# A change to a kernel

A Trainium2 kernel in raw Bass. Each change is traced through the code before it is run; then its result is given, and at the end why.

## The inputs

From the reference program:

~~~python
kernel_name = 'mk_gnn_resnorm_d1_gnn_r8_718a2d'
~~~

The reference program's inputs, by name, type and shape:

~~~text
x: float32 [6250, 64]
src: int32 [206250]
dst: int32 [206250]
edge_attr_64: float32 [206250, 64]
L0_gnn_Wq: float32 [3, 64, 64]
L0_gnn_bq: float32 [3, 64]
L0_gnn_Wk: float32 [3, 64, 64]
L0_gnn_bk: float32 [3, 64]
L0_gnn_Wv: float32 [3, 64, 64]
L0_gnn_bv: float32 [3, 64]
L0_gnn_We: float32 [3, 64, 64]
L0_gnn_Ws: float32 [3, 64, 64]
L0_gnn_bs: float32 [3, 64]
L0_gnn_ln_gamma: float32 [2, 64]
L0_gnn_ln_beta: float32 [2, 64]
~~~

## The kernel

This version passes the check below. Parts that the changes do not touch are left out, as marked.

~~~python
from contextlib import ExitStack
import concourse.bass as bass
from concourse import mybir
F32 = mybir.dt.float32
BF16 = mybir.dt.bfloat16
I32 = mybir.dt.int32
ALU = mybir.AluOpType
ACT = mybir.ActivationFunctionType
AX = mybir.AxisListType
N, E, D, L = 6250, 206250, 64, 3
P = 128
T = 13
EC = T * P
SLOTS = 4
GROUPS = -(-E // (EC * SLOTS))
C = GROUPS * SLOTS
W = 64
NWIN = -(-N // W)
U0B = 4
U0N = -(-(N + W) // (U0B * P))
NP = U0N * U0B * P
PAD_DST = 1 << 20
F2 = 2 * D
UC = F2 + 1
FP = 3 * D
UW = UC + D
SC = UC + 1
UPITCH = 160
BIG = 3.0e38
M_INIT = -1.5e38
LN_EPS = 1e-5
FORCE_GENERAL = 0
def gnn_kernel(nc, x, xT, src, dst, edge, w_qT, w_ke, w_sk, w_ve, w_vec, out, x_table, u_table):
    with ExitStack() as ctx:
        def sb(name, shape, dt=F32):
            return ctx.enter_context(nc.sbuf_tensor(name, shape, dt))
        def ps(name, shape, dt=F32):
            return ctx.enter_context(nc.psum_tensor(name, shape, dt))
        def sem(name):
            return ctx.enter_context(nc.semaphore(name))
        dst_i = sb("dst_i", [P, (C + 1) * T], I32)
# ... lines 42 to 73 left out
        u_win = [sb(f"u_win{s}", [P, UW]) for s in range(SLOTS)]
        x0 = [sb(f"x0{s}", [W, D]) for s in range(SLOTS)]
# ... lines 76 to 115 left out
        shift = sb("shift", [W, 1])
        big = sb("big", [P, max(U0N * U0B * UW, NWIN * SC)])
        u0_out = big[:, 0:U0N * U0B * UW].rearrange("p (b f) -> p b f", f=UW)
        all_flat = big[0:W, 0:NWIN * SC]
        all_state = all_flat.rearrange("p (w f) -> p w f", f=SC)
        u_ps = ps("u_ps", [P, 6, 512])
        neT_ps = u_ps[:, 5, :].bitcast(BF16).rearrange("p (j e) -> p j e", e=P)
        max_ps = ps("max_ps", [P, 512])
        agg_ps = ps("agg_ps", [P, 512])
        cmT = max_ps[0:W, 0:P]
        m_bc = max_ps[:, P:P + W]
# ... lines 127 to 132 left out
        def u_slot(t):
            return u_ps[:, t // 3, (t % 3) * UPITCH:(t % 3) * UPITCH + UC]
# ... lines 135 to 150 left out
        u0_copied = sem("u0_copied")
        x_stored = sem("x_stored")
        u_stored = sem("u_stored")
        out_stored = sem("out_stored")
        layer_stored = sem("layer_stored")
        layer_w = sem("layer_w")
        edge_loaded = [sem(f"edge_loaded{s}") for s in range(SLOTS)]
        rows_loaded = [sem(f"rows_loaded{s}") for s in range(SLOTS)]
        uwin_loaded = [sem(f"uwin_loaded{s}") for s in range(SLOTS)]
        x0_loaded = [sem(f"x0_loaded{s}") for s in range(SLOTS)]
        idx_ready = sem("idx_ready")
        rel_ready = sem("rel_ready")
# ... lines 163 to 186 left out
        sums_copied = sem("sums_copied")
        merged = sem("merged")
        aggT_done = sem("aggT_done")
        aggT_ready = sem("aggT_ready")
        dpos_ready = sem("dpos_ready")
        dinv_ready = sem("dinv_ready")
        some_ready = sem("some_ready")
        skip_ready = sem("skip_ready")
        o_done = sem("o_done")
        xo_ready = sem("xo_ready")
# ... lines 197 to 201 left out
        xn_ready = sem("xn_ready")
        xnew_ready = sem("xnew_ready")
        xnT_done = sem("xnT_done")
        xnT_ready = sem("xnT_ready")
        uo_done = sem("uo_done")
        uo_ready = sem("uo_ready")
        mx_ready = sem("mx_ready")
        mneg_ready = sem("mneg_ready")
        ex_ready = sem("ex_ready")
        lse_ready = sem("lse_ready")
        shift_ready = sem("shift_ready")
        logp_ready = sem("logp_ready")
        res_bns = sem("res_bns")
        res_mv = sem("res_mv")
        res_lnv = sem("res_lnv")
        res_rstd = sem("res_rstd")
        res_ready = sem("res_ready")
        sp_mark = sem("sp_mark")
        pool_mark = sem("pool_mark")
        pe_mark = sem("pe_mark")
        dve_mark = sem("dve_mark")
        win_free = sem("win_free")
        win_landed = sem("win_landed")
        win_loaded = sem("win_loaded")
        rows_stored = sem("rows_stored")
        rows_kept = sem("rows_kept")
        window_merged = sem("window_merged")
        state_set = sem("state_set")
        state_got = sem("state_got")
        N_WEIGHTS = 6
        STEPS = C * NWIN + NWIN
        block = ctx.enter_context(nc.Block())
        def rows(table, row):
            return table[bass.ds(row, W), :]
        @block.sync
        def _(sp):
            sp.dma_start(src_l[:, 0:C * T], src).then_inc(src_loaded, 16)
            sp.dma_start(dst_i[:], dst).then_inc(dst_loaded, 16)
            sp.dma_start(qT_sb[:], w_qT).then_inc(weights_loaded, 16)
            sp.dma_start(ke_sb[:], w_ke).then_inc(weights_loaded, 16)
            sp.dma_start(g_all[:, :, UC:UW], w_sk).then_inc(weights_loaded, 16)
            sp.dma_start(xT1[0:D, :], xT).then_inc(weights_loaded, 16)
            sp.dma_start(ve_all[:], w_ve).then_inc(weights_loaded, 16)
            sp.dma_start(vec_all[:], w_vec).then_inc(weights_loaded, 16)
            def load_edges(c, s):
                e = edge[bass.ds(c, 1), :, :].rearrange("a p (t d) -> (a p) t d", d=D)
                sp.dma_start(feat[s][:, :, D:F2], e).then_inc(edge_loaded[s], 16)
            def load(l, c, s, last):
                node = sp.value_load(dst_i[0:1, bass.ds(c * T, 1)], min_val=0, max_val=N - 1)
                load_edges(c, s)
                for h in range(2):
                    sp.dma_start(u_win[s][h * W:(h + 1) * W, :], rows(u_table, l * NP + node)).then_inc(uwin_loaded[s], 16)
                if last:
                    sp.dma_start(x0[s][:], rows(x, node)).then_inc(x0_loaded[s], 16)
            def store(l, c, s, last):
                node = sp.value_load(dst_i[0:1, bass.ds(c * T, 1)], min_val=0, max_val=N - 1)
                if last:
                    c1 = sp.snap(c + 1)
                    sp.wait_ge(res_ready, c1)
                    sp.dma_start(rows(out, node), xnew[s][:]).then_inc(out_stored, 16)
                    sp.wait_ge(out_stored, 16 * c1)
                else:
                    n = sp.snap(l * C + c)
                    x_row = sp.snap(l * NP + node)
                    u_row = sp.snap((l + 1) * NP + node)
                    sp.wait_ge(uo_ready, n + 1)
                    sp.dma_start(rows(x_table, x_row), xnew[s][:]).then_inc(x_stored, 16)
                    sp.dma_start(rows(u_table, u_row), u_out[s][:]).then_inc(u_stored, 16)
                    sp.wait_ge(x_stored, 16 * (n + 1))
                    sp.wait_ge(u_stored, 16 * (n + 1 + U0N))
                sp.sem_inc(sp_mark, 1)
            def sorted_layer(l, last):
                for s in range(SLOTS):
                    load(l, s, s, last)
                with sp.Fori(1, GROUPS) as g:
                    for s in range(SLOTS):
                        store(l, (g - 1) * SLOTS + s, s, last)
                        load(l, g * SLOTS + s, s, last)
                for s in range(SLOTS):
                    store(l, C - SLOTS + s, s, last)
                sp.sem_inc(layer_stored, 1)
            def load_window(row, j):
                sp.wait_ge(win_free, j + 1)
                sp.sem_inc(sp_mark, 1)
                for h in range(2):
                    sp.dma_start(u_win[0][h * W:(h + 1) * W, :], rows(u_table, row)).then_inc(win_landed, 16)
                sp.wait_ge(win_landed, 32)
                sp.sem_clear(win_landed)
                sp.sem_inc(win_loaded, 1)
            def general_layer(l, last):
                with sp.Fori(0, GROUPS) as g:
                    for s in range(SLOTS):
                        c = sp.snap(g * SLOTS + s)
                        load_edges(c, s)
                        with sp.Fori(0, NWIN) as w:
                            load_window(l * NP + w * W, l * STEPS + c * NWIN + w)
                with sp.Fori(0, NWIN) as w:
                    n = sp.snap(l * NWIN + w)
                    row = sp.snap(w * W)
                    if last:
                        sp.dma_start(x0[0][:], rows(x, row)).then_inc(rows_stored, 16)
                        sp.wait_ge(rows_stored, 16)
                        sp.sem_clear(rows_stored)
                    load_window(l * NP + row, l * STEPS + C * NWIN + w)
                    if last:
                        sp.wait_ge(res_ready, w + 1)
                        sp.dma_start(rows(out, row), xnew[0][:]).then_inc(rows_stored, 16)
                        sp.wait_ge(rows_stored, 16)
                    else:
                        x_row = sp.snap(l * NP + row)
                        u_row = sp.snap((l + 1) * NP + row)
                        sp.wait_ge(uo_ready, n + 1)
                        sp.dma_start(rows(x_table, x_row), xnew[0][:]).then_inc(rows_stored, 16)
                        sp.dma_start(rows(u_table, u_row), u_out[0][:]).then_inc(rows_stored, 16)
                        sp.wait_ge(rows_stored, 32)
                    sp.sem_clear(rows_stored)
                    sp.sem_inc(rows_kept, 1)
                sp.sem_inc(layer_stored, 1)
            for i in range(U0N):
                sp.wait_ge(u0_copied, i + 1)
                r = u_table[i * U0B * P:(i + 1) * U0B * P, :].rearrange("(b p) f -> p b f", p=P)
                sp.dma_start(r, u0_out[:, i * U0B:(i + 1) * U0B, :]).then_inc(u_stored, 16)
            for l in range(L - 1):
                sp.dma_start(x_table[l * NP:(l + 1) * NP, :], x).then_inc(x_filled, 16)
            sp.wait_ge(u_stored, 16 * U0N)
            sp.wait_ge(x_filled, 16 * (L - 1))
            sp.wait_ge(flag_ready, 1)
            general = sp.value_load(flag_i[:], min_val=0, max_val=1)
            with sp.If(general):
                with sp.Fori(0, L - 1) as l:
                    general_layer(l, False)
                general_layer(L - 1, True)
            with sp.Else():
                with sp.Fori(0, L - 1) as l:
                    sorted_layer(l, False)
                sorted_layer(L - 1, True)
                sp.wait_ge(out_stored, 16 * C)
                sp.wait_ge(x_stored, 16 * (L - 1) * C)
                sp.wait_ge(u_stored, 16 * ((L - 1) * C + U0N))
        @block.gpsimd
        def _(pool):
            nc.gpsimd.iota(iota_i[:], pattern=[[1, P]], base=0, channel_multiplier=0).then_inc(iota_ready, 1)
            nc.gpsimd.iota(diag_i[:], pattern=[[1, P]], base=0, channel_multiplier=-1).then_inc(iota_ready, 1)
            def gather(table, n1, s):
                pool.wait_ge(idx_ready, n1)
                pool.sem_inc(pool_mark, 1)
                for t in range(T):
                    nc.gpsimd.indirect_dma_start(
                        feat[s][:, t, 0:D], None, table, bass.IndirectOffsetOnAxis(idx[s][:, t:t + 1], 0),
                    ).then_inc(rows_loaded[s], 16)
            def layer(table, l):
                for s in range(SLOTS):
                    gather(table, l * C + s + 1, s)
                with pool.Fori(1, GROUPS) as g:
                    for s in range(SLOTS):
                        n1 = pool.snap((l * C + s + 1) + g * SLOTS)
                        pool.wait_ge(merged, n1 - SLOTS)
                        gather(table, n1, s)
            layer(x, 0)
# ... lines 361 to 364 left out
        def _(act):
            nc.scalar.preload_act_table_set("natural_log_exp_and_others")
            for l in range(L):
                act.wait_ge(g_mm, l + 1)
                act.wait_ge(weights_loaded, 16 * N_WEIGHTS)
                nc.scalar.activation(g_all[:, l, 0:UC], u_ps[0:D + 1, l, 0:UC], ACT.Copy, scale=D ** -0.5).then_inc(g_ready, 1)
            for i in range(U0N):
                act.wait_ge(u0_mm, i + 1)
                for h in range(2):
# ... lines 374 to 376 left out
            def mask_rows(n1):
                act.wait_ge(neT_done, n1)
                for half in (slice(0, W), slice(W, P)):
                    nc.scalar.activation(mT_by[half, 0, 0:(T + 1) // 2, :], neT_ps[0:W, 0:(T + 1) // 2, :], ACT.Copy,
                                         scale=-1.0, bias=1.0)
                    ins = nc.scalar.activation(mT_by[half, 1, 0:T // 2, :], neT_ps[W:P, 0:T // 2, :], ACT.Copy,
                                               scale=-1.0, bias=1.0)
                ins.then_inc(mT_ready, 1)
            def u_high(s):
                nc.scalar.copy(u_parts[:, 0:UC], u_win[s][:, 0:UC]).then_inc(high_ready, 1)
            def u_middle(n1):
                act.wait_ge(rest_ready, n1)
                nc.scalar.copy(u_parts[W:P, 0:UC], u_rest[W:P, :])
                nc.scalar.copy(u_mid[:], u_rest[0:W, :]).then_inc(mid_ready, 1)
            def copy_sums(k, n1):
                act.wait_ge(agg_done, n1)
                nc.scalar.copy(state[k][0:W, 0:UC], agg).then_inc(sums_copied, 1)
            def factor(m, n1):
                act.wait_ge(mdif_ready, n1)
                nc.scalar.activation(m_fac[0:m, :], m_dif[0:m, :], ACT.Exp).then_inc(mfac_ready, 1)
            def exponentials(n1):
                act.wait_ge(shifted, n1)
                nc.scalar.activation(prob[:], score[:], ACT.Exp).then_inc(prob_ready, 1)
            def copy_aggT(n1):
                act.wait_ge(aggT_done, n1)
                nc.scalar.copy(aggT[:], aggT_ps).then_inc(aggT_ready, 1)
            def inverse_std(n1, mv_done, ln_done, done):
                act.wait_ge(mv_done, n1)
                nc.scalar.activation(lnv[:], mv[:, 1:2], ACT.Ln, bias=eps_t[0:W, :]).then_inc(ln_done, 1)
                act.wait_ge(ln_done, n1)
                nc.scalar.activation(rstd[:], lnv[:], ACT.Exp, scale=-0.5).then_inc(done, 1)
            def node_std(n1, c1, last):
                if last:
                    act.wait_ge(mneg_ready, c1)
                    nc.scalar.activation(ex[:], xr[:], ACT.Exp, bias=mneg[:], accum_out=esum[:]).then_inc(ex_ready, 1)
                    act.wait_ge(ex_ready, c1)
                    nc.scalar.activation(lse[:], esum[:], ACT.Ln).then_inc(lse_ready, 1)
                    inverse_std(c1, res_mv, res_lnv, res_rstd)
                else:
                    inverse_std(n1, mv_ready, lnv_ready, rstd_ready)
            def node_copies(s, n1, last):
                if not last:
                    act.wait_ge(xnT_done, n1)
                    nc.scalar.copy(xnT[0:D, :], xnT_ps).then_inc(xnT_ready, 1)
                    act.wait_ge(uo_done, n1)
                    nc.scalar.copy(u_out[s][:], uo_ps).then_inc(uo_ready, 1)
            def layer_weights(l, last):
                nc.scalar.copy(ve_cur[:], ve_all[:, bass.ds(l, 1), :].rearrange("p a d -> p (a d)"))
                ins = nc.scalar.copy(vec_cur[:], vec_all[:, bass.ds(l, 1), :].rearrange("p a d -> p (a d)"))
                if not last:
                    ins = nc.scalar.copy(g_next[:], g_all[:, bass.ds(l + 1, 1), :].rearrange("p a d -> p (a d)"))
                ins.then_inc(layer_w, 1)
            def chunk(l, c, g1, s, last, before, more2):
                n = act.snap(l * C + c)
                n1 = act.snap(n + 1)
                if before:
                    copy_sums(1 - s % 2, n)
                act.wait_ge(old_done, n1)
                nc.scalar.copy(old[:], old_ps).then_inc(old_ready, 1)
                if before:
                    copy_aggT(n)
                factor(1, n1)
                exponentials(n1)
                if more2:
                    act.wait_ge(uwin_loaded[(s + 2) % SLOTS], 32 * (g1 + 1 if s >= SLOTS - 2 else g1))
                    act.wait_ge(u_gathered, n + 2)
                    u_high((s + 2) % SLOTS)
                if before:
                    node_std(n, c, last)
                if more2:
                    mask_rows(n + 3)
                    u_middle(n + 3)
                if before:
                    node_copies((s - 1) % SLOTS, n, last)
            def sorted_layer(l, last):
                layer_weights(l, last)
                act.wait_ge(uwin_loaded[0], 32 * (l * GROUPS + 1))
                u_high(0)
                u_middle(l * C + 1)
                mask_rows(l * C + 1)
                act.wait_ge(uwin_loaded[1], 32 * (l * GROUPS + 1))
                act.wait_ge(u_gathered, l * C + 1)
                u_high(1)
                u_middle(l * C + 2)
                mask_rows(l * C + 2)
                for s in range(SLOTS):
                    chunk(l, s, l * GROUPS + 1, s, last, s > 0, True)
                with act.Fori(1, GROUPS - 1) as g:
                    g1 = act.snap(l * GROUPS + g + 1)
                    for s in range(SLOTS):
                        chunk(l, g * SLOTS + s, g1, s, last, True, True)
                for s in range(SLOTS):
                    chunk(l, C - SLOTS + s, l * GROUPS + GROUPS, s, last, True, s < SLOTS - 2)
                n = act.snap(l * C + C)
                copy_sums(1, n)
                copy_aggT(n)
                node_std(n, C, last)
                node_copies(SLOTS - 1, n, last)
            def general_layer(l, last):
                layer_weights(l, last)
                with act.Fori(0, C * NWIN) as j:
                    n1 = act.snap(l * (C * NWIN) + j + 1)
                    act.wait_ge(win_loaded, l * STEPS + j + 1)
                    u_high(0)
                    u_middle(n1)
                    mask_rows(n1)
                    factor(W, n1)
                    exponentials(n1)
                    copy_sums(0, n1)
                with act.Fori(0, NWIN) as w:
                    n1 = act.snap(l * NWIN + w + 1)
                    copy_aggT(n1)
                    node_std(n1, w + 1, last)
                    node_copies(0, n1, last)
            act.wait_ge(flag_ready, 1)
            general = act.value_load(flag_i[:], min_val=0, max_val=1)
            with act.If(general):
                with act.Fori(0, L - 1) as l:
                    general_layer(l, False)
                general_layer(L - 1, True)
            with act.Else():
                with act.Fori(0, L - 1) as l:
                    sorted_layer(l, False)
                sorted_layer(L - 1, True)
        @block.vector
        def _(dve):
# ... lines 503 to 516 left out
            for l in range(1, L):
                nc.vector.tensor_scalar(src_l[:, l * C * T:(l + 1) * C * T], src_l[:, 0:C * T], float((l - 1) * NP), None, ALU.add)
            nc.vector.tensor_copy(src_l[:, L * C * T:], src_l[:, 0:SLOTS * T])
            dve.wait_ge(dst_loaded, 16)
            nc.vector.tensor_copy(dst_f[:], dst_i[:]).then_inc(dst_ready, 1)
            dve.wait_ge(iota_ready, 2)
            nc.vector.tensor_copy(iota_n[:], iota_i[:])
            nc.vector.tensor_scalar(wbase[:], iota_i[:, 0:NWIN], float(W), None, ALU.mult)
            nc.vector.tensor_scalar(row_id[:], diag_i[:, 0:1], -1.0, None, ALU.mult)
            nc.vector.tensor_scalar(ident[:], diag_i[:], 0.0, None, ALU.is_equal)
            nc.vector.tensor_scalar(ident_b[:], diag_i[:], 0.0, None, ALU.is_equal).then_inc(const_ready, 1)
            dve.wait_ge(const_ready, 2)
            dve.wait_ge(base_mm, 1)
# ... lines 530 to 533 left out
            dve.wait_ge(test_step, 1)
            nc.vector.tensor_scalar(sel_all[:], step_b[0:W + 1, :], row_id[0:W + 1, :], None, ALU.is_equal)
            nc.vector.memset(lim[:, C - 1:C], float(W - 1))
            nc.vector.tensor_scalar(lim[:, 0:C - 1], step_b[:, 1:C], float(W - 1), None, ALU.min).then_inc(test_step, 1)
            full = dst_f[:, 0:C * T].rearrange("p (c t) -> p c t", t=T)
            nc.vector.tensor_tensor(far[:], full, base_b[:, 0:C].unsqueeze(2).to_broadcast([P, C, T]),
# ... lines 540 to 547 left out
            nc.vector.tensor_reduce(bad[:, 0:1], wide[:], AX.XY, ALU.add)
            nc.vector.tensor_scalar(lim[:], step_b[:], float(W), None, ALU.is_gt).then_inc(test_step, 1)
            nc.vector.tensor_scalar(bad[:, 2:3], base_b[:, 0:1], 0.0, float(FORCE_GENERAL), ALU.is_gt, ALU.add)
            nc.vector.tensor_scalar(bad[:, 3:4], base_b[:, C - 1:C], float(N - W), None, ALU.is_lt)
            dve.wait_ge(test_step, 7)
            nc.vector.tensor_reduce(bad[:, 1:2], lim[:], AX.X, ALU.add).then_inc(test_step, 1)
            dve.wait_ge(test_step, 8)
            nc.vector.tensor_reduce(bad_n[:], bad[:], AX.X, ALU.add).then_inc(bad_ready, 1)
            dve.wait_ge(bad_mm, 1)
            nc.vector.tensor_scalar(flag_f[:], max_ps[0:1, 256:257], 1.0, None, ALU.min).then_inc(test_step, 1)
            dve.wait_ge(test_step, 9)
            nc.vector.tensor_copy(flag_i[:], flag_f[:]).then_inc(flag_ready, 1)
            def node_mask(c, base, k, n1):
                nc.vector.tensor_scalar(rel[:], dst_f[:, bass.ds(c * T, T)], base, None, ALU.subtract).then_inc(rel_ready, 1)
                dve.wait_ge(rel_ready, n1)
                nc.vector.tensor_tensor(ne[k][:], rel[:].unsqueeze(2).to_broadcast([P, T, W]),
                                        iota_n[:, 0:W].unsqueeze(1).to_broadcast([P, T, W]), ALU.not_equal).then_inc(ne_ready, 1)
            def u_remainder(s, n1):
                dve.wait_ge(high_ready, n1)
                nc.vector.tensor_tensor(u_rest[:], u_win[s][:, 0:UC], u_parts[:, 0:UC], ALU.subtract).then_inc(rest_ready, 1)
            def u_last(n1):
                dve.wait_ge(mid_ready, n1)
                nc.vector.tensor_tensor(u_parts[0:W, UC:2 * UC], u_rest[0:W, :], u_mid[:], ALU.subtract).then_inc(parts_ready, 1)
            def scores(s, g1, n1):
                dve.wait_ge(u_gathered, n1)
                dve.wait_ge(edge_loaded[s], 16 * g1)
                dve.wait_ge(rows_loaded[s], (16 * T) * g1)
                for t in range(T):
                    ins = nc.vector.tensor_tensor_reduce(dot_out[:, t, :], feat[s][:, t, 0:UC], u_slot(t), 1.0, 0.0,
                                                         ALU.mult, ALU.add, alpha[:, t:t + 1])
                ins.then_inc(dots_done, 1)
            def maxima(k, n1):
                dve.wait_ge(dots_done, n1)
                nc.vector.scalar_tensor_tensor(score[:], ne[k][:], -BIG, alpha[:].unsqueeze(2).to_broadcast([P, T, W]),
                                               ALU.mult, ALU.add).then_inc(score_ready, 1)
                dve.wait_ge(score_ready, n1)
                nc.vector.tensor_reduce(cmax[:], score[:].rearrange("p t n -> p n t"), AX.X, ALU.max).then_inc(cmax_ready, 1)
            def subtract_max(n1):
                dve.wait_ge(m_bc_done, n1)
                nc.vector.tensor_tensor(score[:], score[:], m_bc.unsqueeze(1).to_broadcast([P, T, W]),
                                        ALU.subtract).then_inc(shifted, 1)
            def node_inverse(k, s, n1):
                nc.vector.tensor_scalar(d_pos[:], state[k][0:W, F2:UC], 1e-30, None, ALU.max).then_inc(dpos_ready, 1)
                dve.wait_ge(dpos_ready, n1)
                nc.vector.reciprocal(d_inv[:], d_pos[:]).then_inc(dinv_ready, 1)
                dve.wait_ge(dinv_ready, n1)
                nc.vector.tensor_tensor(some[:], state[k][0:W, F2:UC], d_inv[:], ALU.mult).then_inc(some_ready, 1)
                dve.wait_ge(some_ready, n1)
                nc.vector.scalar_tensor_tensor(skip[:], vec_cur[:, 0:D], some[:], u_win[s][0:W, UC:UW], ALU.mult,
                                               ALU.add).then_inc(skip_ready, 1)
            def node_out(n1, c1, last):
                dve.wait_ge(o_done, n1)
                dve.wait_ge(skip_ready, n1)
                nc.vector.scalar_tensor_tensor(xo[:], o_ps, d_inv[:], skip[:], ALU.mult, ALU.add).then_inc(xo_ready, 1)
                dve.wait_ge(xo_ready, n1)
                nc.vector.tensor_scalar(xr[:], xo[:], 0.0, None, ALU.max).then_inc(xr_ready, 1)
                dve.wait_ge(xr_ready, n1)
                if last:
                    nc.vector.tensor_reduce(mx[:], xr[:], AX.X, ALU.max).then_inc(mx_ready, 1)
                    dve.wait_ge(mx_ready, c1)
                    nc.vector.tensor_scalar(mneg[:], mx[:], -1.0, None, ALU.mult).then_inc(mneg_ready, 1)
                else:
                    nc.vector.bn_stats(bns[:], xr[:]).then_inc(bns_ready, 1)
                    dve.wait_ge(bns_ready, n1)
                    dve.sem_inc(dve_mark, 1)
                    nc.vector.bn_aggr(mv[:], bns[:]).then_inc(mv_ready, 1)
            def node_norm(s, n1, c1, last, x0_here=None):
                if last:
                    dve.wait_ge(lse_ready, c1)
                    nc.vector.tensor_tensor(shift[:], mx[:], lse[:], ALU.add).then_inc(shift_ready, 1)
                    if x0_here is not None:
                        dve.wait_ge(x0_loaded[s], x0_here)
                    dve.wait_ge(shift_ready, c1)
                    nc.vector.scalar_tensor_tensor(xn[:], xr[:], shift[:], x0[s][:], ALU.subtract,
                                                   ALU.add).then_inc(logp_ready, 1)
                    dve.wait_ge(logp_ready, c1)
                    nc.vector.bn_stats(bns[:], xn[:]).then_inc(res_bns, 1)
                    dve.wait_ge(res_bns, c1)
                    dve.sem_inc(dve_mark, 1)
                    nc.vector.bn_aggr(mv[:], bns[:]).then_inc(res_mv, 1)
                    dve.wait_ge(res_rstd, c1)
                    nc.vector.tensor_scalar(xnew[s][:], xn[:], mv[:, 0:1], rstd[:], ALU.subtract, ALU.mult).then_inc(res_ready, 1)
                else:
                    dve.wait_ge(mv_ready, n1)
                    nc.vector.scalar_tensor_tensor(xn[:], xr[:], mv[:, 0:1], vec_cur[:, D:2 * D], ALU.subtract,
                                                   ALU.mult).then_inc(xn_ready, 1)
                    dve.wait_ge(rstd_ready, n1)
                    dve.wait_ge(xn_ready, n1)
                    nc.vector.scalar_tensor_tensor(xnew[s][:], xn[:], rstd[:], vec_cur[:, 2 * D:3 * D], ALU.mult,
                                                   ALU.add).then_inc(xnew_ready, 1)
            def merge(k, n1):
                dve.wait_ge(sums_copied, n1)
                dve.wait_ge(mfac_ready, n1)
                nc.vector.scalar_tensor_tensor(state[k][0:1, 0:UC], old[:, 0:UC], m_fac[0:1, :], state[k][0:1, 0:UC],
                                               ALU.mult, ALU.add).then_inc(merged, 1)
            def chunk(l, c, g1, s, last, before, more, more2):
                n = dve.snap(l * C + c)
                n1 = dve.snap(n + 1)
                k = s % 2
                ps = (s - 1) % SLOTS
                scores(s, g1, n1)
                if more:
                    u_last(n + 2)
                nc.vector.tensor_copy(idx[s][:], src_l[:, bass.ds((n + SLOTS) * T, T)]).then_inc(idx_ready, 1)
                if before:
                    dve.wait_ge(prob_ready, n)
                maxima(k, n1)
                if before:
                    merge(1 - k, n)
                nc.vector.tensor_copy(sel[:], sel_all[:, bass.ds(c, 1)]).then_inc(sel_ready, 1)
                dve.wait_ge(cmT_done, n1)
                nc.vector.tensor_reduce(cm[:], cmT, AX.X, ALU.max).then_inc(cm_ready, 1)
                if before:
                    dve.wait_ge(merged, n)
                    node_inverse(1 - k, ps, n)
                dve.wait_ge(cm_ready, n1)
                dve.wait_ge(old_ready, n1)
                nc.vector.tensor_tensor(cm[0:1, :], cm[0:1, :], old[:, UC:SC], ALU.max).then_inc(m_ready, 1)
                dve.wait_ge(m_ready, n1)
                nc.vector.tensor_scalar(diag[:], ident[0:W, 0:W], cm[:], M_INIT, ALU.mult, ALU.max).then_inc(diag_ready, 1)
                nc.vector.tensor_tensor(m_dif[0:1, :], old[:, UC:SC], cm[0:1, :], ALU.subtract).then_inc(mdif_ready, 1)
                nc.vector.tensor_scalar(state[k][0:W, UC:SC], cm[:], M_INIT, None, ALU.max)
                subtract_max(n1)
                if before:
                    node_out(n, c, last)
                if more2:
                    node_mask(c + 2, base_b[:, bass.ds(c + 2, 1)], k, n + 3)
                    u_remainder((s + 2) % SLOTS, n + 3)
                if before:
                    node_norm(ps, n, c, last, 16 * (g1 - (L - 1) * GROUPS - (s == 0)) if last else None)
            def sorted_layer(l, last):
                n0 = dve.snap(l * C)
                dve.wait_ge(layer_w, l + 1)
                node_mask(0, base_b[:, 0:1], 0, n0 + 1)
                u_remainder(0, n0 + 1)
                u_last(n0 + 1)
                node_mask(1, base_b[:, 1:2], 1, n0 + 2)
                u_remainder(1, n0 + 2)
                for s in range(SLOTS):
                    chunk(l, s, l * GROUPS + 1, s, last, s > 0, True, True)
                with dve.Fori(1, GROUPS - 1) as g:
                    g1 = dve.snap(l * GROUPS + g + 1)
                    for s in range(SLOTS):
                        chunk(l, g * SLOTS + s, g1, s, last, True, True, True)
                for s in range(SLOTS):
                    chunk(l, C - SLOTS + s, l * GROUPS + GROUPS, s, last, True, s < SLOTS - 1, s < SLOTS - 2)
                n = dve.snap(l * C + C)
                merge(1, n)
                dve.wait_ge(merged, n)
                node_inverse(1, SLOTS - 1, n)
                node_out(n, C, last)
                node_norm(SLOTS - 1, n, C, last, 16 * GROUPS if last else None)
            def general_step(l, c, g1, s, w):
                n1 = dve.snap(l * (C * NWIN) + c * NWIN + w + 1)
                m_old = all_flat[:, bass.ds(w * SC + UC, 1)]
                sums = all_flat[:, bass.ds(w * SC, UC)]
                node_mask(c, wbase[:, bass.ds(w, 1)], 0, n1)
                u_remainder(0, n1)
                u_last(n1)
                scores(s, g1, n1)
                maxima(0, n1)
                dve.wait_ge(cmT_done, n1)
                nc.vector.tensor_reduce(cm[:], cmT, AX.X, ALU.max).then_inc(cm_ready, 1)
                dve.wait_ge(cm_ready, n1)
                nc.vector.tensor_tensor(m_new[:], cm[:], m_old, ALU.max).then_inc(m_ready, 1)
                dve.wait_ge(m_ready, n1)
                nc.vector.tensor_scalar(diag[:], ident[0:W, 0:W], m_new[:], None, ALU.mult).then_inc(diag_ready, 1)
                nc.vector.tensor_tensor(m_dif[:], m_old, m_new[:], ALU.subtract).then_inc(mdif_ready, 1)
                subtract_max(n1)
                dve.wait_ge(sums_copied, n1)
                dve.wait_ge(mfac_ready, n1)
                nc.vector.scalar_tensor_tensor(sums, sums, m_fac[:], state[0][0:W, 0:UC], ALU.mult, ALU.add)
                nc.vector.tensor_copy(m_old, m_new[:]).then_inc(window_merged, 1)
                dve.wait_ge(window_merged, n1)
            def general_layer(l, last):
                dve.wait_ge(layer_w, l + 1)
                nc.vector.memset(all_flat, 0.0).then_inc(state_set, 1)
                dve.wait_ge(state_set, 2 * l + 1)
                nc.vector.memset(all_state[:, :, UC:SC], M_INIT).then_inc(state_set, 1)
                dve.wait_ge(state_set, 2 * l + 2)
                dve.sem_inc(dve_mark, 1)
                with dve.Fori(0, GROUPS) as g:
                    g1 = dve.snap(l * GROUPS + g + 1)
                    for s in range(SLOTS):
                        c = dve.snap(g * SLOTS + s)
                        with dve.Fori(0, NWIN) as w:
                            general_step(l, c, g1, s, w)
                        nc.vector.memset(m_dif[:], 0.0).then_inc(merged, 1)
                        dve.wait_ge(merged, l * C + c + 1)
                        nxt = dve.snap((l * C + c + SLOTS) * T)
                        nc.vector.tensor_copy(idx[s][:], src_l[:, bass.ds(nxt, T)]).then_inc(idx_ready, 1)
                with dve.Fori(0, NWIN) as w:
                    n1 = dve.snap(l * NWIN + w + 1)
                    nc.vector.tensor_copy(state[0][0:W, :], all_flat[:, bass.ds(w * SC, SC)]).then_inc(state_got, 1)
                    dve.wait_ge(state_got, n1)
                    dve.wait_ge(win_loaded, l * STEPS + C * NWIN + w + 1)
                    node_inverse(0, 0, n1)
                    node_out(n1, w + 1, last)
                    node_norm(0, n1, w + 1, last)
                    dve.wait_ge(rows_kept, n1)
            dve.wait_ge(flag_ready, 1)
            general = dve.value_load(flag_i[:], min_val=0, max_val=1)
            with dve.If(general):
                dve.wait_ge(u_stored, 16 * U0N)
                with dve.Fori(0, L - 1) as l:
                    general_layer(l, False)
                general_layer(L - 1, True)
            with dve.Else():
                with dve.Fori(0, L - 1) as l:
                    sorted_layer(l, False)
                sorted_layer(L - 1, True)
        @block.tensor
        def _(pe):
            pe.sem_inc(win_free, 1)
            pe.wait_ge(const_ready, 1)
            pe.wait_ge(dst_ready, 1)
            firsts = dst_f[0:1, :].rearrange("p (c t) -> p c t", t=T)[:, :, 0]
            nc.tensor.matmul(max_ps[:, 0:C + 1], ones[0:1, :], firsts, start=True, stop=True).then_inc(base_mm, 1)
            pe.wait_ge(weights_loaded, 16 * N_WEIGHTS)
            for l in range(L):
                nc.tensor.matmul(u_ps[0:D + 1, l, 0:UC], qT_sb[:, l, :], ke_sb[:, l, :], start=True, stop=True).then_inc(g_mm, 1)
            pe.wait_ge(g_ready, L)
            for i in range(U0N):
                if i >= 2:
                    pe.wait_ge(u0_copied, i - 1)
                for b in range(U0B):
                    r = (i * U0B + b) * P
                    ins = nc.tensor.matmul(u_ps[:, 2 * (i % 2) + b // 2, (b % 2) * 256:(b % 2) * 256 + UW], xT1[:, r:r + P],
                                           g_all[:, 0, :], start=True, stop=True)
                ins.then_inc(u0_mm, 1)
            pe.wait_ge(bad_ready, 1)
            pe.wait_ge(base_ready, 1)
            nc.tensor.matmul(max_ps[0:1, 256:257], bad_n[:], ones[:, 0:1], start=True, stop=True).then_inc(bad_mm, 1)
            def turn_mask(k, n1):
                pe.wait_ge(ne_ready, n1)
                for t in range(0, T, 2):
                    w = min(2, T - t) * W
                    ins = nc.tensor.transpose(neT_ps[0:w, t // 2, :], ne[k][:, t:t + w // W, :].rearrange("p t n -> p (t n)"),
                                              ident_b[:])
                ins.then_inc(neT_done, 1)
            def gather_u(n1):
                pe.wait_ge(mT_ready, n1)
                pe.wait_ge(parts_ready, n1)
                for t in range(T):
                    nc.tensor.matmul(u_slot(t), mT[:, t, :], u_parts[:, 0:UC], start=True, stop=False)
                    ins = nc.tensor.matmul(u_slot(t), mT[:, t, :], u_parts[:, UC:2 * UC], start=False, stop=True)
                ins.then_inc(u_gathered, 1)
            def turn_max(n1):
                pe.wait_ge(cmax_ready, n1)
                pe.sem_inc(pe_mark, 1)
                nc.tensor.transpose(cmT, cmax[:], ident[:]).then_inc(cmT_done, 1)
            def spread_max(n1):
                pe.wait_ge(diag_ready, n1)
                nc.tensor.matmul(m_bc, ones[0:W, :], diag[:], start=True, stop=True).then_inc(m_bc_done, 1)
            def sums(s, n1):
                pe.wait_ge(prob_ready, n1)
                for t in range(T):
                    ins = nc.tensor.matmul(agg, prob[:, t, :], feat[s][:, t, 0:UC], start=(t == 0), stop=(t == T - 1))
                ins.then_inc(agg_done, 1)
            def turn_sums(k):
                nc.tensor.transpose(aggT_ps, state[k][0:W, 0:F2], ident[0:W, 0:W]).then_inc(aggT_done, 1)
            def node_product(n1):
                pe.wait_ge(aggT_ready, n1)
                nc.tensor.matmul(o_ps, aggT[:], ve_cur[:], start=True, stop=True).then_inc(o_done, 1)
            def node_rows(s, n1):
                pe.wait_ge(xnew_ready, n1)
                pe.sem_inc(pe_mark, 1)
                nc.tensor.transpose(xnT_ps, xnew[s][:], ident[0:W, 0:W]).then_inc(xnT_done, 1)
                pe.wait_ge(xnT_ready, n1)
                nc.tensor.matmul(uo_ps, xnT[:], g_next[:], start=True, stop=True).then_inc(uo_done, 1)
            def chunk(l, c, s, last, before, more, more2):
                n = pe.snap(l * C + c)
                n1 = pe.snap(n + 1)
                k = s % 2
                turn_max(n1)
                if before:
                    pe.wait_ge(merged, n)
                    pe.sem_inc(pe_mark, 1)
                    turn_sums(1 - k)
                pe.wait_ge(sel_ready, n1)
                pe.sem_inc(pe_mark, 1)
                nc.tensor.matmul(old_ps, sel[:], state[1 - k][:], start=True, stop=True).then_inc(old_done, 1)
                spread_max(n1)
                if before:
                    node_product(n)
                if more:
                    gather_u(n + 2)
                if more2:
                    turn_mask(k, n + 3)
                if before:
                    pe.wait_ge(xo_ready, n)
                    pe.sem_inc(pe_mark, 1)
                sums(s, n1)
                if before and not last:
                    node_rows((s - 1) % SLOTS, n)
                    pe.wait_ge(uo_ready, n)
                    pe.sem_inc(pe_mark, 1)
            def sorted_layer(l, last):
                pe.wait_ge(layer_w, l + 1)
                turn_mask(0, l * C + 1)
                gather_u(l * C + 1)
                turn_mask(1, l * C + 2)
                for s in range(SLOTS):
                    chunk(l, s, s, last, s > 0, True, True)
                with pe.Fori(1, GROUPS - 1) as g:
                    for s in range(SLOTS):
                        chunk(l, g * SLOTS + s, s, last, True, True, True)
                for s in range(SLOTS):
                    chunk(l, C - SLOTS + s, s, last, True, s < SLOTS - 1, s < SLOTS - 2)
                n = pe.snap(l * C + C)
                pe.wait_ge(merged, n)
                pe.sem_inc(pe_mark, 1)
                turn_sums(1)
                node_product(n)
                if not last:
                    node_rows(SLOTS - 1, n)
                    pe.wait_ge(uo_ready, n)
            def general_layer(l, last):
                pe.wait_ge(layer_w, l + 1)
                pe.sem_inc(pe_mark, 1)
                with pe.Fori(0, GROUPS) as g:
                    for s in range(SLOTS):
                        with pe.Fori(0, NWIN) as w:
                            j = pe.snap((g * SLOTS + s) * NWIN + w)
                            n1 = pe.snap(l * (C * NWIN) + j + 1)
                            turn_mask(0, n1)
                            gather_u(n1)
                            turn_max(n1)
                            spread_max(n1)
                            sums(s, n1)
                            pe.wait_ge(window_merged, n1)
                            pe.sem_inc(win_free, 1)
                with pe.Fori(0, NWIN) as w:
                    n1 = pe.snap(l * NWIN + w + 1)
                    pe.wait_ge(state_got, n1)
                    pe.sem_inc(pe_mark, 1)
                    turn_sums(0)
                    node_product(n1)
                    if not last:
                        node_rows(0, n1)
                        pe.wait_ge(uo_ready, n1)
                    pe.wait_ge(rows_kept, n1)
                    pe.sem_inc(win_free, 1)
# ... lines 891 to 900 left out
def kernel(**inputs):
# ... lines 902 to 905 left out
    def chunked(edges, fill):
        full = np.concatenate([edges, np.full(C * EC - E, fill, edges.dtype)])
        return full.reshape(C, P, T).transpose(1, 0, 2)
# ... lines 909 to 927 left out
    aps = {k: nc.dram_tensor(k, v.shape, mybir.dt.from_np(v.dtype), kind="ExternalInput").ap() for k, v in arrays.items()}
    aps["out"] = nc.dram_tensor("out", (NP, D), F32, kind="ExternalOutput").ap()
    aps["x_table"] = nc.dram_tensor("x_table", ((L - 1) * NP, D), F32, kind="Internal").ap()
    aps["u_table"] = nc.dram_tensor("u_table", (L * NP, UW), F32, kind="Internal").ap()
# ... lines 932 to 935 left out
~~~

## The check

Each version is built for the chip and then run in the instruction-level simulator with its race detector on. The run must end, and the outputs must be finite and agree with the reference within bounds. A version can fail by a data race, a semaphore race, a deadlock, NaN or inf, wrong values, a read of memory that it has not written, or a refusal by the build. The simulator fills memory that was never written with NaN and refuses most reads of bytes that still belong to an earlier tile. The race detector takes semaphore waits and drains, with what follows from them, as order. Queue order serves between TensorE's matmuls and transposes, except in the row-tile case below; on another engine it does not order a compute instruction's write after an earlier compute instruction's read, whatever the distance. It also counts as data races, when nothing orders them, two engines on one PSUM bank and 32-partition quadrant, reads included; two matmuls from different row tiles of one tiling mode into one bank and quadrant; and two Pool instructions in which different Q7 cores both read or both write the same 16 partitions, the cores being counted from each operand's start partition. A wait on an engine's compute instruction covers its earlier compute instructions. Most reads of SBUF or PSUM bytes last written under another tensor's name are refused, padding included.

## Change 1, to the kernel above

~~~diff
--- before.py
+++ after.py
@@ -246,13 +246,21 @@
             def load_edges(c, s):
                 e = edge[bass.ds(c, 1), :, :].rearrange("a p (t d) -> (a p) t d", d=D)
                 sp.dma_start(feat[s][:, :, D:F2], e).then_inc(edge_loaded[s], 16)
-            def load(l, c, s, last):
+            def load(l, c, s, first):
                 node = sp.value_load(dst_i[0:1, bass.ds(c * T, 1)], min_val=0, max_val=N - 1)
+                u_row = sp.snap(l * NP + node)
+                if not first:
+                    free = sp.snap((l * C + c) - (SLOTS - 1))
+                    sp.wait_ge(merged, free)
+                    sp.sem_inc(sp_mark, 1)
+                    sp.wait_ge(skip_ready, free)
+                    sp.sem_inc(sp_mark, 1)
+                for h in range(2):
+                    sp.dma_start(u_win[s][h * W:(h + 1) * W, :], rows(u_table, u_row)).then_inc(uwin_loaded[s], 16)
                 load_edges(c, s)
-                for h in range(2):
-                    sp.dma_start(u_win[s][h * W:(h + 1) * W, :], rows(u_table, l * NP + node)).then_inc(uwin_loaded[s], 16)
-                if last:
-                    sp.dma_start(x0[s][:], rows(x, node)).then_inc(x0_loaded[s], 16)
+            def load_x(c, s):
+                node = sp.value_load(dst_i[0:1, bass.ds(c * T, 1)], min_val=0, max_val=N - 1)
+                sp.dma_start(x0[s][:], rows(x, node)).then_inc(x0_loaded[s], 16)
             def store(l, c, s, last):
                 node = sp.value_load(dst_i[0:1, bass.ds(c * T, 1)], min_val=0, max_val=N - 1)
                 if last:
@@ -272,11 +280,15 @@
                 sp.sem_inc(sp_mark, 1)
             def sorted_layer(l, last):
                 for s in range(SLOTS):
-                    load(l, s, s, last)
+                    load(l, s, s, True)
+                    if last:
+                        load_x(s, s)
                 with sp.Fori(1, GROUPS) as g:
                     for s in range(SLOTS):
+                        load(l, g * SLOTS + s, s, False)
                         store(l, (g - 1) * SLOTS + s, s, last)
-                        load(l, g * SLOTS + s, s, last)
+                        if last:
+                            load_x(g * SLOTS + s, s)
                 for s in range(SLOTS):
                     store(l, C - SLOTS + s, s, last)
                 sp.sem_inc(layer_stored, 1)
~~~

### Trace

1. The diff, in order.
- `load` takes `first` instead of `last`, snaps `u_row`, and unless `first` snaps `free` and waits on `merged` and `skip_ready`, each followed by an increment of `sp_mark`.
- The two `u_win[s]` DMAs now precede `load_edges(c, s)`. They touch `u_win`, `feat`, `uwin_loaded` and `edge_loaded`.
- `load_x(c, s)` is split off. It touches `x0[s]` and `x0_loaded[s]`.
- `sorted_layer` on SP: the first four loads pass `True`, with `load_x` in the last layer. In the loop `load` of chunk c moves ahead of `store` of chunk c-4, and `load_x` comes after that store.

2. Numbers. EC = 13*128 = 1664, and a group holds 6656 edges. 206250/6656 gives GROUPS = 31, so C = 124. The SP loop has g = 1..30. At g=1, s=0 it loads chunk 4 and then stores chunk 0. At g=15, s=2 it loads 62 and stores 58. At g=30, s=3 it loads 123 and stores 119.

3. Is `free` the right count? For chunk 4 of layer 0, free = 4-3 = 1. DVE increments `merged` for chunk 0 through `merge(1 - k, n)` with n = 1, in the step of chunk 1, and `node_inverse` gives `skip_ready` its first increment there. For chunk 62 free = 59, the count of chunk 58. For chunk 123 free = 120, the count of chunk 119. In layer 1 the base of 124 is added and both counters have run to 124. The counts match.

4. Can the early load overwrite `u_win[s]` while chunk c-4 reads it? There are three readers. ACT's `u_high` increments `high_ready`, for which `u_remainder` waits. `u_remainder` runs on DVE before the skip. The skip reads `u_win[s][0:W, UC:UW]` and increments `skip_ready`. The wait on `skip_ready` covers all three.

5. Can it overwrite `feat[s][:, :, D:F2]` too early? DVE's `scores` of chunk c-4 come before its merge. PE's `sums` end in `agg_done`, ACT's `copy_sums` waits for that and increments `sums_copied`, and `merge` waits for `sums_copied`. The wait on `merged` closes it. Pool's gathers write columns 0:D, disjoint from the edge DMA.

6. Do shared DMA counts mix? The new pair on `uwin_loaded[s]` is issued after `skip_ready`, which follows ACT's wait on the previous multiple of 32. `edge_loaded[s]` was waited for in `scores` of c-4, before `merged`. The Trainium skill's DMA page warns that two transfers in flight on one semaphore can meet a wait early; here the earlier count was already consumed. The two halves of one pair are only waited for as a full 32. No semaphore race shows.

7. Is there a cycle? Load of chunk 4 needs the skip of chunk 0, done in DVE step 1, which needs data of chunk 1 and, for ACT's prefetch, `u_win[3]`, already loaded. Store 0 needs `uo_ready` 1, produced in step 1. Load 5 needs the skip of chunk 1, in step 2, which prefetches `u_win` of chunk 4, already issued. The middle trip is the same: load 62 needs step 59, which prefetches chunk 61. At the end load 123 needs step 120, which prefetches 122. No cycle.

8. DRAM. The early load reads rows from `l * NP + node`; the store of that layer writes `(l + 1) * NP + node` in `u_table`. The regions are disjoint. The first four loads of a layer still follow every store of the layer before, each with its waits on `x_stored` and `u_stored`.

9. `x0[s]` in the last layer. `load_x` of chunk c follows `store` of c-4, which waits for `res_ready`, after the read of `x0[s]`. `node_norm` of chunk c waits for the same `x0_loaded` count as before: 16 at chunk 0, 16*31 at chunk 123. Closed.

10. What did the removed order provide besides? `store` reads `xnew[s]` and `u_out[s]` by DMA and then waits for completion. Formerly `load` of chunk c came after that, so DVE's wait on `edge_loaded[s]` for chunk c also put the store of c-4 before DVE's next write of `xnew[s]`. Now load c is issued before store c-4, and that link is gone. Neither `node_norm` (when not last) nor `node_copies` waits for `x_stored` or `u_stored`.

11. Does a later load replace it? For chunk 4, `xnew[0]` is rewritten by `node_norm` in DVE step 5, after `scores` has waited for edges of chunk 5. Load 5 is issued after SP's waits for store 0. The write is ordered. `u_out[0]` on ACT follows through `xnew_ready`, PE and `uo_done`. For chunk 62, step 63 waits for load 63, which follows store 58. For chunk 122, step 123 waits for load 123, which follows store 118. All hold.

12. What of chunk 123, slot 3? Its `node_norm(SLOTS - 1, n, C, last, ...)` stands in the tail, with no step 124 and no load 124. SP's last trip issues load 123, then store 119 from `xnew[3]` and `u_out[3]`, and then only stores. In layers 0 and 1 the tail waits are `mv_ready`, `xn_ready` and `rstd_ready`, fed by DVE and ACT. These chains reach back to load 123, before store 119. Pool's gather for chunk 123 waits on `idx_ready` and `merged`, neither a product of the store.

13. So in a non-last layer DVE's `nc.vector.scalar_tensor_tensor(xnew[s][:], ...)` for chunk 123 is unordered against the DMA `rows(x_table, x_row), xnew[s][:]` of chunk 119. ACT's `nc.scalar.copy(u_out[s][:], uo_ps)` is in the same position against the `u_table` DMA. The last layer is covered: `load_x(123, 3)` follows `wait_ge(out_stored, ...)`, and `node_norm` waits for it.

14. Do left-out lines matter? Those near 361-364 hold the rest of Pool's layers. A wait there for a finished layer would come after the conflict. The printed bodies of DVE, ACT and PE for the sorted layer are complete.

15. Weighing. Counts, deadlock, semaphores, `u_win`, `feat` and `x0` hold. One fault remains, on every run through layer 0: the tail's write of `xnew[3]`, and then of `u_out[3]`, has no order after the store of chunk 119. About three chunk steps separate them, so values would probably be right, but a detector that accepts only waits and drains, with what follows from them, as order should report it. The forecast is a data race.

Verdict before the run: it fails with a data race (chance of passing: 7 in 100).

### Result

The version failed with a data race.

~~~text
RaceCondition: Single-core race (core 0)
WRITE(xnew3) without proper synchronization with prior op READ(xnew3) that updates x_stored to 1920, but this WRITE only waited on x_stored >= 1904. The prior op is SDMA packets on HWDGE queue of SP (qSPDynamicHW) engines 0,1,2,3,4,5,6,7,8,9,10,11,12,13,14,15 (#633 on engine 0).
Prior Instruction I-941 :  SP DMACopy out=[dt.float32@x_table_set:R[SP_tmp_939][[64, 64], [1, 64]], R64[SP_bcreg1_lo:SP_bcreg1_hi]] in=[dt.float32@xnew3_set:[[64, 64], [1, 64]], R64[SP_bcreg1_lo:SP_bcreg1_hi]] queue=qSPDynamicHW mode=Copy oob_is_err=True cce_op=AluOpType.bypass single_packet=False ant_dge_precooked=False  update:S[x_stored]+=16
Current Instruction I-5524 : DVE TensorScalarPtr wait:S[xn_ready]>=R[DVE_tmp_5226] out=[dt.float32@xnew3_set:[[64, 64], [1, 64]]] in=[dt.float32@xn_set:[[64, 64], [1, 64]], dt.float32@rstd_set:[[1, 64], [1, 1]], dt.float32@vec_cur_set+128:[[192, 64], [1, 64]]] op0=AluOpType.mult reverse0=False op1=AluOpType.add reverse1=False apply_transpose=False is_tensor_scalar_addr=False is_scalar_tensor_tensor=True is_tensor_tensor_scan=False negate_second_output=False  update:S[xnew_ready]++1
~~~

## Trying a fix

Step 13 found this fault: the message's prior read is chunk 119's layer-0 store, 16*120 = 1920 on `x_stored`; 1904 = 16*119 is chunk 118's. DVE's tail needs waits for chunk 119's `x_stored` and `u_stored`; ACT inherits the latter through `xnew_ready` and `uo_done`.

~~~diff
--- before.py
+++ after.py
@@ -709,4 +709,7 @@
                 node_inverse(1, SLOTS - 1, n)
                 node_out(n, C, last)
+                if not last:
+                    dve.wait_ge(x_stored, 16 * (n - SLOTS))
+                    dve.wait_ge(u_stored, 16 * (n - SLOTS + U0N))
                 node_norm(SLOTS - 1, n, C, last, 16 * GROUPS if last else None)
             def general_step(l, c, g1, s, w):
~~~

In layer 0 the waits are 1920 and 16*133 = 2128, exactly SP's own after store 119. SP issues store 120 only after both, so its increments follow the counted ones and make no semaphore race. Store 119 needs `uo_ready` 120, produced in step 120, so no cycle arises. The early loads stay. The risk left is a second fault in a later layer, which the run had not reached; a pass is likely. Chance of passing: 88 in 100.

The patched version passed the check.

The pass confirms that the two waits in DVE's tail order the writes after store 119, in layer 0 and in layer 1, and that no further fault showed in this check; it was not run on a chip. The patch cures the fault and keeps the early loads. The `xnew[3]` write now also waits for the `u_table` store; the `u_stored` wait could instead precede ACT's `u_out[3]` copy. Neither wait was tested alone.

## Why change 1 failed

The rule is the check's own: it takes semaphore waits and drains, with what follows from them, as order, so chunk steps in between do not order a write after a DMA's read. Before the change, load 123 was issued after store 119 and its waits, so `dve.wait_ge(edge_loaded[s], 16 * g1)` for chunk 123 carried that order to the tail.

On a chip the order is missing too: the Trainium skill's DMA page names the completion semaphore as the author's ordering. Chunk 119's row could be overwritten before it is read. The intervening chunk steps make that unlikely; not run.

The trace in hindsight. The forecast was right. Steps 10 to 13 decided it: the link lost through `edge_loaded[s]`, its replacement by the next load, and the missing load 124. The result confirms step 13's claim for `xnew[3]`. The same claim for `u_out[3]` was not reported by the run, which stopped at the first race; the patched version orders that write as well, through DVE's wait on `u_stored`, but no run tested that wait alone. Step 14 made a guess about the Pool lines left out, which the forecast needed; the reported race shows that they give the `xnew[3]` write no order after store 119. The harmless-value estimate in step 15 is not run.

To carry over. When a load is moved ahead of a store in a slot pipeline, find which waits on that load also ordered later writes after the store, and check the last chunk, which has no following load to take over.
